# A change to a kernel

A Trainium2 kernel in raw Bass. Each change is traced through the code before it is run; then its result is given, and at the end why.

## The inputs

From the reference program:

~~~python
kernel_name = 'mk_xattn_ffn_d1_seqx_r8_d59c8d'
~~~

The reference program's inputs, by name, type and shape:

~~~text
x: float32 [64, 64, 256]
ctx_1024: float32 [64, 64, 128]
fside_BxSx2_0: float32 [64, 64, 2]
L0_xattn_Wq: float32 [256, 256]
L0_xattn_Wkv: float32 [128, 512]
L0_xattn_Wout: float32 [256, 256]
L0_xattn_bout: float32 [256]
L0_ffn_Wg: float32 [8, 256]
L0_ffn_W1: float32 [8, 176, 256]
L0_ffn_W2: float32 [8, 176, 256]
L0_ffn_W3: float32 [8, 256, 176]
~~~

## The kernel

This version passes the check below. Parts that the changes do not touch are left out, as marked.

~~~python
import math
from contextlib import ExitStack
import numpy as np
import concourse.bass as bass
from concourse import mybir
P = 128
ALU = mybir.AluOpType
ACT = mybir.ActivationFunctionType
F32 = mybir.dt.float32
FR = mybir.dt.float32r
BF16 = mybir.dt.bfloat16
I32 = mybir.dt.int32
U32 = mybir.dt.uint32
AX_X = mybir.AxisListType.X
MAGIC = 1.5 * 2.0 ** 23
EPS = 1e-5
class Turn:
    def __init__(self, i, c, u=2):
        self.i, self.c, self.u = i, c, u
    def plus(self, d):
        return Turn(self.i, self.c + d, self.u)
    def times(self, m, d=0):
        return self.i * (self.u * m) + (self.c * m + d)
    @property
    def n(self):
        return self.times(1)
    def slot(self, ring):
        return self.c % ring
    def round(self, ring):
        return self.i * (self.u // ring) + self.c // ring
    @property
    def par(self):
        return self.slot(2)
    @property
    def half(self):
        return self.round(2)
    def n_from(self, first):
        return not isinstance(self.i, int) or self.n >= first
    def within(self, end):
        return not isinstance(self.i, int) or 0 <= self.n < end
def xattn_ffn_kernel(nc, x, ctx_in, pos, Wq, Wkv, Wout, bout, Wg, W1, W2, W3, out):
    B, N, D = x.shape
    CD = ctx_in.shape[2]
    E, H, _ = W1.shape
    TOKENS = B * N
    T = TOKENS // P
    KC = D // P
    HEADS, HD = 32, 8
    RG = 4
    GH = 4
    GW = GH * HD
    TR = 4
    SCALE = float(np.float32(1.0) / np.sqrt(np.float32(HD)))
    H2 = 64
    HP = P + H2
    RC = TOKENS + P
    NBLK = 2 * TOKENS // P + E - 1
    SPARE = E - 1
    NPAIR = T + 6
    RW = D + 2
    NOWHERE = 1 << 20
    GROUPS = (12, 16, 20, 24, 28, T)
    T1, NG = GROUPS[0], len(GROUPS)
    FULL = 2 * T1 - E + 1
    UNITS = T // 2
    XOWN = 8
    assert N == 64 and P == 2 * N and T % 8 == 0 and CD == P and D == 2 * P
    x_rows = x.rearrange("b n d -> (b n) d")
    ctx_rows = ctx_in.rearrange("b n d -> (b n) d")
    out_rows = out.rearrange("b n d -> (b n) d")
    pos_rows = pos.rearrange("b n c -> (b n c)").rearrange("(t r) -> t r", t=T)
    routed = nc.dram_tensor("routed_rows", (E * RC + SPARE * P, RW), F32, kind="Internal").ap()
    results = nc.dram_tensor("result_rows", (2 * TOKENS, D), F32, kind="Internal").ap()
    with ExitStack() as es:
        def sb(name, shape, dt=F32):
            return es.enter_context(nc.sbuf_tensor(name, shape, dt))
        def sem(name):
            return es.enter_context(nc.semaphore(name))
        ps_s = es.enter_context(nc.psum_tensor("logit_banks", [P, RG * 512], F32))
        ps_qkv = es.enter_context(nc.psum_tensor("qkv_banks", [P, 1024], F32))
        ps_nd = es.enter_context(nc.psum_tensor("bank6", [P, 512], F32))
        ps_tr = es.enter_context(nc.psum_tensor("bank7", [P, 512], F32))
        banks = [ps_s[:, n * 512:(n + 1) * 512] for n in range(RG)] + [ps_qkv[:, 0:512], ps_qkv[:, 512:1024],
                                                                       ps_nd, ps_tr]
        ps_q, ps_a, ps_rank = ps_qkv[:, 0:D], ps_qkv[:, D:D + E], ps_qkv[:, D + E:D + 2 * E]
        last_ranks = ps_nd[:, D + E:D + 4 * E]
        ps_cnt = last_ranks[:, 2 * E:3 * E]
        ps_mT = ps_qkv[0:HEADS, D + 2 * E:D + 2 * E + P]
        ps_half = ps_qkv[:, D + 2 * E + P:D + 3 * E + P]
        ps_k, ps_v = ps_qkv[:, 512:768], ps_qkv[:, 768:1024]
        xres = sb("xres", [P, T, D])
        late_x = xres[:, XOWN:T, :].rearrange("p t d -> p (t d)")
        w12b = late_x[:, 0:E * D].rearrange("p (e d) -> p e d", e=E)
        w3_raw = late_x[:, E * D:E * D + KC * E * (HP + H2)].rearrange("p (c e h) -> p c e h", c=KC, e=E)
# ... lines 95 to 118 left out
        chosen = sb("chosen", [P, E], BF16)
        seen = sb("seen", [P, E], BF16)
        place = sb("place", [P, E])
        place2 = sb("place2", [P, 2, E])
        slots = sb("slots", [P, TR, 2], I32)
        ident = sb("ident", [P, P])
        tri = sb("tri", [P, P], BF16)
        ones_bf = sb("ones_bf", [P, P], BF16)
        mask32 = sb("mask32", [P, 32])
        mask = sb("mask", [P, GH])
# ... lines 129 to 151 left out
        RB = 8
# ... lines 153 to 163 left out
        row_i = sb("row_i", [1, NBLK], I32)
        cnts = sb("cnts", [P, NG, E])
        ups = sb("ups", [P, NG, E])
        half_down = sb("half_down", [P, E])
# ... lines 168 to 190 left out
        with ExitStack() as startup:
            def first(name, shape):
                return startup.enter_context(nc.sbuf_tensor(name, shape, F32))
# ... lines 194 to 199 left out
        with ExitStack() as attention:
            def early(name, shape):
                return attention.enter_context(nc.sbuf_tensor(name, shape, F32))
# ... lines 203 to 211 left out
        def kqT(t):
            return kqT_ring[t.slot(3)].rearrange("p (x n) -> p x n", x=4)
# ... lines 214 to 248 left out
        gate_x_done, gate_done = sem("gate_x_done"), sem("gate_done")
# ... lines 250 to 262 left out
        blk_in = [sem(f"blk_in{n}") for n in range(RB)]
        bT_hi, hT_hi = sem("bT_hi"), sem("hT_hi")
        bT_done, bT_sb, h_done, silu_done, gated_done, hT_done, hT_sb, y_done, y_copied = (
            sem(s) for s in ("bT_done", "bT_sb", "h_done", "silu_done", "gated_done", "hT_done", "hT_sb",
                             "y_done", "y_copied"))
        y_out = [sem(f"y_out{n}") for n in range(RB)]
        dest_done = sem("dest_done")
        gap_done, lean_done = sem("gap_done"), sem("lean_done")
        full_in, rest_in = sem("full_in"), sem("rest_in")
        wg_done, wg_sb = sem("wg_done"), sem("wg_sb")
        y_back = [sem(f"y_back{n}") for n in range(4)]
        half_done, o_done = sem("half_done"), sem("o_done")
        o_stored = [sem(f"o_stored{n}") for n in range(4)]
        N_POOL_CONST, N_DVE_CONST, N_W = 10, 11, 2
        NW12 = E * KC
        NWT = NW12 + E
        wt_banks = [banks[0], banks[1], banks[2], banks[3]]
        ps_pos = banks[3][:, 0:2 * T]
        ps_h, ps_y, ps_hT = banks[0:2], banks[2:4], banks[4:6]
        woutT, boutT = late[:, 0:512], late[:, 512:768]
        y_half = rope_a[:].rearrange("p (a d) -> p a d", a=2)
        def weight_copy(n):
            ps = wt_banks[n % 4]
            if n < NW12:
                hi = w12_hi[:, n // KC, n % KC, :]
                return hi, ps[:, 0:2 * H], [(w12_lo[:, n // KC, n % KC, :], ps[:, 0:2 * H], hi)]
            e = n - NW12
            rest = w3_hi[H2:P, e, 1, :]
            return (w3_hi[:, e].rearrange("p c d -> p (c d)"), ps[:, 0:2 * D],
                    [(w3_lo[:, e], ps[:, 0:D], w3_hi[:, e, 0, :]), (rest, ps[H2:P, D:2 * D], rest)])
        def rank_of(t):
            return ps_rank if t.n < T - 2 else last_ranks[:, (t.n - T + 2) * E:(t.n - T + 3) * E]
        def is_first(t, ahead):
            return isinstance(t.i, int) and t.c == -ahead
        def unrolled(t):
            return isinstance(t.i, int)
        JOIN = 7
        def joined(ffn_body, b):
            def do(stage, k):
                if k.within(NBLK):
                    stage(k)
            ffn_body(do, Turn(0, b, RB))
        def tile(n):
            return Turn(0, n, TR)
        block = es.enter_context(nc.Block())
        def apart(eng):
            eng.sem_inc(waits_over, 1)
        def wait_past(eng, semaphore, value):
            if not (isinstance(value, int) and value <= 0):
                eng.wait_ge(semaphore, value)
        def pipeline(body):
            def do(stage, t, *args):
                if t.within(T):
                    stage(t, *args)
            for c in range(-6, T):
                body(do, Turn(0, c, TR))
        def blocks(eng, body, first, after, prepare=None):
            def do(stage, b):
                if b.within(NBLK):
                    stage(b)
            for c in range(first, NBLK + after):
                if prepare and c > RB and c < NBLK and ((c - 2) % RB == 0 or c == FULL - 1):
                    prepare(c - 2)
                body(do, Turn(0, c, RB))
        def group_of(v):
            return min(g for g in GROUPS if g >= 2 * v + 2)
        def blocks_before(g):
            return min(2 * g + E - 1, NBLK)
        load_at = []
        for v in range(UNITS):
            ready = blocks_before(group_of(v)) + 6
            load_at.append(max(ready, load_at[-1] + 2, load_at[0] + 5 * v // 2) if load_at else ready)
        def units_loaded(c):
            return [v for v in range(UNITS) if load_at[v] == c]
        def units_combined(c):
            return [v for v in range(UNITS) if load_at[v] + 4 == c]
        def starts_group(v):
            return v == 0 or group_of(v) != group_of(v - 1)
        def pad_experts(eng, first):
            counts = [eng.alloc_register(f"count{first + n}") for n in range(E // 2)]
            eng.load(counts, cnt_i[0:1, first:first + E // 2])
            for n, reg in enumerate(counts):
                rows = eng.snap(reg, min_val=0, max_val=TOKENS)
                eng.dma_start(routed[bass.ds(rows + (first + n) * RC, P), :], pad_row[:]).then_inc(pad_in, 16)
        def upto(value):
            return min(value, T) if isinstance(value, int) else value
        def upto2(value):
            return min(value, 2 * T) if isinstance(value, int) else value
        @block.sync
        def _(sp):
            def load_tile(t):
                wait_past(sp, xb_done, t.n - 1)
                wait_past(sp, xT_done, t.n - 1)
                sp.dma_start(x_sb[:, t.par, :], x_rows[bass.ds(t.times(P), P), :]).then_inc(in_tile[t.par], 16)
                sp.dma_start(ctx_sb[:, t.par, :], ctx_rows[bass.ds(t.times(P), P), :]).then_inc(in_tile[t.par], 16)
# ... lines 358 to 382 left out
            def send_max(t):
                sp.wait_ge(mT_sb, t.n + 1)
                wait_past(sp, st_done, t.times(2))
                for r in range(RG):
                    sp.dma_start(ms[32 * r:32 * r + 1, :].rearrange("a (g n) -> a g n", n=P),
                                 mT[8 * r:8 * r + 8, t.par, :]).then_inc(ms_in, 16)
            def body(do, t):
                do(send_max, t.plus(1))
                if t.n_from(-4):
                    do(load_tile, t.plus(6))
                if t.c == 2:
                    sp.wait_ge(pool_const, N_POOL_CONST)
                load_ffn(t.c)
                if t.c == T1 + 9:
                    sp.wait_ge(full_done, 2)
                    sp.dma_start(row_i[0:1, 0:FULL], full_i[0:FULL, 0:1]).then_inc(full_in, 16)
                    sp.dma_start(exp_i[0:1, 0:FULL], full_i[0:FULL, 1:2]).then_inc(full_in, 16)
            pipeline(body)
            back = results.rearrange("(v p r) d -> v p (r d)", p=P, r=4)
            def load_block(b):
                wait_past(sp, bT_done, b.n - RB + 1)
                apart(sp)
                wait_past(sp, dest_done, b.n - RB + 1)
                apart(sp)
                row = sp.value_load(row_i[0:1, bass.ds(b.n, 1)], min_val=0, max_val=E * RC + (SPARE - 1) * P)
                sp.dma_start(xb[:, b.slot(RB), :], routed[bass.ds(row, P), :]).then_inc(blk_in[b.slot(RB)], 16)
            def load_results(v):
                if starts_group(v):
                    for n in range(RB):
                        sp.wait_ge(y_out[n], 16 * len(range(n, blocks_before(group_of(v)), RB)))
                wait_past(sp, o_done, v - 3)
                sp.dma_start(y_in[:, v % 4].rearrange("p a k d -> p (a k d)"), back[v]).then_inc(y_back[v % 4], 16)
            def store_unit(v):
                sp.wait_ge(o_done, v + 1)
                sp.dma_start(out_rows[v * 2 * P:(v + 1) * 2 * P, :].rearrange("(a p) d -> p a d", p=P), o_sb[:, v % 4])\
                    .then_inc(o_stored[v % 4], 16)
            sp.wait_ge(full_in, 32)
            for par in range(TR):
                sp.wait_ge(scattered[par], 32 * len(range(par, T1, TR)))
            def move_units(it):
                for v in units_loaded(it):
                    load_results(v)
                for v in units_combined(it - 1):
                    store_unit(v)
            for c in range(NBLK):
                if c == FULL:
                    sp.wait_ge(rest_in, 32)
                    sp.wait_ge(pad_in, 16 * E)
                    sp.wait_ge(spare_in, 16 * SPARE)
                    for par in range(TR):
                        sp.wait_ge(scattered[par], 32 * (T // TR))
                load_block(Turn(0, c, RB))
                if c == 2 * RB:
                    sp.wait_ge(cnt_i_done, 1)
                    pad_experts(sp, 0)
                    pad_experts(sp, E // 2)
                if c == FULL - 1:
                    sp.wait_ge(rest_done, 2)
                    sp.dma_start(row_i[0:1, FULL:NBLK], rest_i[FULL:NBLK, 0:1]).then_inc(rest_in, 16)
                    sp.dma_start(exp_i[0:1, FULL:NBLK], rest_i[FULL:NBLK, 1:2]).then_inc(rest_in, 16)
                move_units(c - RB - 1)
            for c in range(NBLK - RB - 1, load_at[-1] + 6):
                move_units(c)
            for u in range(4):
                sp.wait_ge(o_stored[u], 16 * (UNITS // 4))
        @block.gpsimd
        def _(pool):
            nc.gpsimd.memset(minus_half[:], -0.5).then_inc(pool_const, 1)
            nc.gpsimd.memset(ident[:], 0.0).then_inc(pool_step, 1)
            nc.gpsimd.memset(mask32[:], 1.0).then_inc(pool_step, 1)
            nc.gpsimd.memset(tri[:], 1.0).then_inc(pool_step, 1)
            nc.gpsimd.memset(pad_row[:], 0.0).then_inc(pool_step, 1)
            pool.wait_ge(pool_step, 4)
            nc.gpsimd.affine_select(out=ident[:], in_=ident[:], compare_op=ALU.not_equal, fill=1.0, base=0,
                                    pattern=[[-1, P]], channel_multiplier=1).then_inc(pool_const, 1)
            nc.gpsimd.affine_select(out=mask32[:], in_=mask32[:], compare_op=ALU.is_ge, fill=0.0, base=0,
                                    pattern=[[-4, 32]], channel_multiplier=1).then_inc(pool_step, 1)
            pool.wait_ge(pool_step, 5)
            nc.gpsimd.affine_select(out=mask32[:], in_=mask32[:], compare_op=ALU.is_ge, fill=0.0, base=3,
                                    pattern=[[4, 32]], channel_multiplier=-1).then_inc(pool_const, 1)
            nc.gpsimd.affine_select(out=tri[:], in_=tri[:], compare_op=ALU.is_gt, fill=0.0, base=0,
                                    pattern=[[1, P]], channel_multiplier=-1).then_inc(pool_const, 1)
            nc.gpsimd.iota(dest_i[:].rearrange("p (v a) k -> p v a k", a=2), [[4 * P, T // 2], [2, 2], [1, 2]], base=0,
                           channel_multiplier=4).then_inc(pool_const, 1)
            nc.gpsimd.iota(iota_ei[:], [[1, E]], base=0, channel_multiplier=0).then_inc(pool_const, 1)
# ... lines 468 to 471 left out
            def pair(t):
                j = t.c + 4
                kinds = slice(0 if t.plus(4).within(T) else 1, 2 if t.plus(-2).within(T) else 1)
                if kinds.start == 0:
                    pool.wait_ge(mv1_done, t.n + 5)
# ... lines 477 to 493 left out
            def normalise_x(t):
                pool.wait_ge(negmean_done, t.n + 1)
                wait_past(pool, xT_done, t.n - 1)
                nc.gpsimd.tensor_scalar(xn[:, t.par, :], x_sb[:, t.par, :], negmean[:, t.n, 0:1],
                                        rstd[:, t.n, 0:1], ALU.add, ALU.mult).then_inc(xn_done, 1)
            def add_bias(t):
                pool.wait_ge(w_in, 16 * N_W)
                if t.n == XOWN:
                    pool.wait_ge(wt_sb, NWT)
                nc.gpsimd.tensor_tensor(xres[:, bass.ds(t.n, 1), :].rearrange("p a d -> p (a d)"),
                                        x_sb[:, t.par, :], bout_sb[:], ALU.add).then_inc(xb_done, 1)
            def mask_keys(t):
                pool.wait_ge(kqT_sb, t.n + 1)
                wait_past(pool, s_done, t.n)
                for c in range(KC):
                    nc.gpsimd.tensor_tensor(
                        km[:, c], kqT(t)[:, KC + c].rearrange("p (b k) -> p b k", b=2).unsqueeze(2).broadcast_to(
                            [P, 2, GH, N]),
                        mask[:].unsqueeze(1).unsqueeze(3).broadcast_to([P, 2, GH, N]), ALU.mult).then_inc(km_done, 1)
            def scatter(t):
                pool.wait_ge(slot_done, t.n + 1)
                pool.wait_ge(x2c_done, t.n + 1)
                for k in range(2):
                    nc.gpsimd.indirect_dma_start(
                        routed[:, :], bass.IndirectOffsetOnAxis(ap=slots[:, t.slot(TR), k:k + 1], axis=0),
                        xs[:, t.slot(TR), k, :], None).then_inc(scattered[t.slot(TR)], 16)
            def rotate(t):
                pool.wait_ge(rope_done, t.n + 1)
                wait_past(pool, kqT_done, t.n)
                nc.gpsimd.tensor_tensor(rot, rope_a[:], rope_b, ALU.add).then_inc(rot_done, 1)
            pool.wait_ge(dve_const, N_DVE_CONST)
            def body(do, t):
                do(rotate, t.plus(2))
                if t.plus(4).within(T) or t.plus(-2).within(T):
                    pair(t)
                do(normalise_x, t.plus(4))
                do(mask_keys, t.plus(2))
                do(scatter, t.plus(-3))
                do(add_bias, t.plus(4))
            pipeline(body)
            def take_dest(b):
                pool.wait_ge(blk_in[b.slot(RB)], b.round(RB) * 16 + 16)
                wait_past(pool, y_out[b.slot(RB)], b.round(RB) * 16)
                apart(pool)
                nc.gpsimd.tensor_copy(blk_dest[:, b.slot(RB):b.slot(RB) + 1], xb[:, b.slot(RB), D:D + 1])
                nc.gpsimd.tensor_copy(blk_w[:, b.slot(RB):b.slot(RB) + 1], xb[:, b.slot(RB), D + 1:RW])\
                    .then_inc(dest_done, 1)
            def store_block(b):
                pool.wait_ge(y_copied, b.n + 1)
                pool.wait_ge(dest_done, b.n + 1)
                apart(pool)
                nc.gpsimd.indirect_dma_start(
                    results[:, :], bass.IndirectOffsetOnAxis(ap=blk_dest[:, b.slot(RB):b.slot(RB) + 1], axis=0),
                    y_sb[:, b.slot(RB), :], None, bounds_check=2 * TOKENS - 1, oob_is_err=False)\
                    .then_inc(y_out[b.slot(RB)], 16)
            def ffn_body(do, b):
                do(take_dest, b)
                do(store_block, b.plus(-2))
# ... lines 552 to 564 left out
        def _(dve):
            V = nc.vector
            def stats_of_x(t):
                dve.wait_ge(in_tile[t.par], t.half * 32 + 32)
                wait_past(dve, mv1_done, t.n)
                V.bn_stats(stats[:, 0, :], x_sb[:, t.par, :]).then_inc(stats1_done, 1)
            def mean_of_x(t):
                dve.wait_ge(stats1_done, t.n + 1)
                V.bn_aggr(mv[:, t.n, 0, :], stats[:, 0, :]).then_inc(mv1_done, 1)
# ... lines 574 to 593 left out
            def keep_gate(t):
                dve.wait_ge(std_done, t.n + 1)
                dve.wait_ge(gate_w_sb, 2)
                V.scalar_tensor_tensor(gate_x[:, t.slot(TR + 1), :], ps_a, std1[:, t.n:t.n + 1], gate_b[:],
                                       ALU.mult, ALU.add).then_inc(gate_x_done, 1)
            def peak(t):
                dve.wait_ge(s_done, t.n + 1)
                for half in range(2):
                    V.tensor_reduce(negmax[:, t.par, 16 * half:16 * half + 16],
                                    ps_s[:, 1024 * half:1024 * half + 1024].rearrange("p (h k) -> p h k", k=N),
                                    AX_X, ALU.max, negate=True).then_inc(max_done, 1)
            def invert_sums(t):
                dve.wait_ge(pv_done, t.times(2, 2))
                wait_past(dve, norm_done, t.n)
                V.reciprocal(rden[:], ps_nd[:, D:2 * D]).then_inc(rden_done, 1)
            def normalise_attn(t):
                dve.wait_ge(rden_done, t.n + 1)
                wait_past(dve, out_done, t.n)
                V.tensor_tensor(attnT[:], ps_nd[:, 0:D], rden[:], ALU.mult).then_inc(norm_done, 1)
            def row(t):
                return xres[:, bass.ds(t.n, 1), :].rearrange("p a d -> p (a d)")
            def residual(t):
                dve.wait_ge(out_done, t.n + 1)
                dve.wait_ge(xb_done, t.n + 1)
                V.tensor_tensor(row(t), ps_nd[:, 0:D], row(t), ALU.add).then_inc(x1_done, 1)
            def scores(t):
                dve.wait_ge(gate_x_done, t.n + 1)
                V.tensor_tensor(gate_s[:], ps_nd[:, D:D + E], gate_x[:, t.slot(TR + 1), :], ALU.add)\
                    .then_inc(gate_done, 1)
            def stats_of_x1(t):
                dve.wait_ge(x1_done, t.n + 1)
                wait_past(dve, mv2_done, t.n)
                V.bn_stats(stats[:, 1, :], row(t)).then_inc(stats2_done, 1)
            def mean_of_x1(t):
                dve.wait_ge(stats2_done, t.n + 1)
                V.bn_aggr(mv[:, t.n + 6, 1, :], stats[:, 1, :]).then_inc(mv2_done, 1)
            def best_scores(t):
                dve.wait_ge(gate_done, t.n + 1)
                wait_past(dve, slot_done, t.n)
                V.max(top8[:, t.n, :], gate_s[:]).then_inc(route_step, 1)
            def best_experts(t):
                dve.wait_ge(route_step, t.times(4, 1))
                V.max_index(idx8[:], top8[:, t.n, :], gate_s[:]).then_inc(route_step, 1)
            def mark_choices(t):
                dve.wait_ge(route_step, t.times(4, 2))
                V.tensor_tensor(gap[:, t.n:t.n + 1], top8[:, t.n, 1:2], top8[:, t.n, 0:1], ALU.subtract)\
                    .then_inc(gap_done, 1)
                V.tensor_tensor(onehot[:], iota_e[:].unsqueeze(1).broadcast_to([P, 2, E]),
                                idx8[:, 0:2].unsqueeze(2).broadcast_to([P, 2, E]), ALU.is_equal).then_inc(route_step, 1)
            def join_choices(t):
                dve.wait_ge(route_step, t.times(4, 3))
                wait_past(dve, rank_done, t.n)
                V.tensor_tensor(chosen[:], onehot[:, 0, :], onehot[:, 1, :], ALU.add).then_inc(top_done, 1)
            def place_tokens(t):
                dve.wait_ge(rank_done, t.n + 1)
                wait_past(dve, chosen_done, t.n)
                if t.n in GROUPS:
                    V.tensor_copy(cnts[:, GROUPS.index(t.n)], ps_half)
                V.tensor_tensor(place[:], rank_of(t), region[:], ALU.add).then_inc(rank_read, 1)
                V.tensor_tensor(seen[:], seen[:], chosen[:], ALU.add).then_inc(chosen_done, 1)
            def select_places(t):
                dve.wait_ge(rank_read, t.n + 1)
                V.tensor_tensor(place2[:], onehot[:], place[:].unsqueeze(1).broadcast_to([P, 2, E]), ALU.mult)\
                    .then_inc(route_step, 1)
            def set_slots(t):
                dve.wait_ge(route_step, t.times(4, 4))
                wait_past(dve, scattered[t.slot(TR)], t.round(TR) * 32)
                with nc.allow_low_precision(reason="sums of one row number and zeros"):
                    V.tensor_reduce(slots[:, t.slot(TR), :], place2[:], AX_X, ALU.add).then_inc(slot_done, 1)
            steps = [0]
            def step(ins):
                steps[0] += 1
                ins.then_inc(dve_step, 1)
                dve.wait_ge(dve_step, steps[0])
            V.memset(ones_row[:], 1.0).then_inc(dve_const, 1)
            V.memset(vst, 0.0).then_inc(dve_const, 1)
            V.memset(seen[:], 0.0).then_inc(dve_const, 1)
            V.memset(w3_raw[:, :, :, H:HP], 0.0).then_inc(dve_const, 1)
            V.memset(ones_bf[:], 1.0).then_inc(dve_const, 1)
            step(V.memset(ones_pair[:], 0.0))
            for par in range(2):
                for h in range(2):
                    ins = V.memset(ones_pair[64 * h:64 * h + 64, par, 16 * h + 8 * par:16 * h + 8 * par + 8], 1.0)
            ins.then_inc(dve_const, 1)
            dve.wait_ge(pool_const, N_POOL_CONST)
            V.tensor_reduce(mask[:], mask32[:].rearrange("p (a h) -> p h a", h=GH), AX_X, ALU.add)\
                .then_inc(dve_const, 1)
            step(V.tensor_copy(iota_e[:], iota_ei[:]))
            V.tensor_scalar(region[:], iota_e[:], float(RC), None, ALU.mult).then_inc(dve_const, 1)
            V.tensor_scalar(region_g[:], iota_e[:].unsqueeze(1).broadcast_to([P, NG, E]), float(RC), None, ALU.mult)\
# ... lines 684 to 692 left out
                def by_head(into, raw):
                    for c in range(2):
                        for i in range(2):
                            ins = V.tensor_copy(
                                into.rearrange("p (c r i x m) -> p c r i x m", c=2, r=RG, i=2, m=4)[:, c, :, i]
                                .rearrange("p r (y z) m -> p r y z m", y=2),
                                raw.rearrange("p (r y c z m i) -> p r y c z m i", r=RG, y=2, c=2, z=2, i=2)[
                                    :, :, :, c, :, :, i])
                    ins.then_inc(wqk_ready, 1)
# ... lines 702 to 718 left out
            def split_weights(which):
                for n in which:
                    dve.wait_ge(wt_hi, n + 1)
                    for lo, ps, hi in weight_copy(n)[2]:
                        ins = V.tensor_tensor(lo, ps, hi.bitcast(F32), ALU.subtract)
                    ins.then_inc(wt_sb, 1)
# ... lines 725 to 757 left out
            def tab(ins):
                tabs[0] += 1
                ins.then_inc(tab_step, 1)
                dve.wait_ge(tab_step, tabs[0])
            def whole(into, count, shift):
                tab(V.tensor_scalar(into, count, 1.0 / P, shift, ALU.mult, ALU.add))
                tab(V.tensor_scalar(into, into, MAGIC, None, ALU.add))
                tab(V.tensor_scalar(into, into, MAGIC, None, ALU.subtract))
            DOWN, UP = -0.5 + 0.5 / P, (P - 1) / P - 0.5 + 0.5 / P
            def full_blocks(step):
                ends = full_end[:, 1:E + 1]
                if step == 0:
                    V.memset(full_end[:, 0:1], 0.0)
                    dve.wait_ge(rank_read, T1 + 1)
                    whole(half_down[:], cnts[:, 0], DOWN)
                if step == 1:
                    tab(V.tensor_tensor_scan(ends, ones_g[:, 0:E], half_down[:], 0.0, ALU.mult, ALU.add))
# ... lines 775 to 787 left out
            def rest_blocks(step):
                flat = "p g e -> p (g e)"
                if step == 0:
                    whole(ups[:].rearrange(flat), cnts[:].rearrange(flat), UP)
                    V.tensor_copy(prior[:, 0], full_cnt[:])
                    tab(V.tensor_copy(prior[:, 1:NG], ups[:, 0:NG - 1]))
# ... lines 794 to 815 left out
            def take_counts():
                dve.wait_ge(cnt_done, 1)
                tab(V.tensor_copy(cnts[:, NG - 1], ps_cnt))
                V.tensor_copy(cnt_i[:], cnts[0:1, NG - 1]).then_inc(cnt_i_done, 1)
            def gate(b):
                dve.wait_ge(silu_done, b.n + 1)
                wait_past(dve, hT_done, b.n - 1)
                V.tensor_tensor(gated[:, b.par, 0:H], act_h[:, b.par, :], ps_h[b.par][:, H:2 * H], ALU.mult)
                V.tensor_tensor(gated[:, b.par, HP:HP + H - P], act_h[:, b.par, P:H], ps_h[b.par][:, H + P:2 * H],
                                ALU.mult).then_inc(gated_done, 1)
            def split_hT(b):
                dve.wait_ge(hT_hi, b.n + 1)
                V.tensor_tensor(h_lo[:, b.par].rearrange("p c t -> p (c t)"), ps_hT[b.par][:, 0:2 * P],
                                h_hi[:, b.par].rearrange("p c t -> p (c t)").bitcast(F32), ALU.subtract).then_inc(hT_sb, 1)
            def split_xbT(b):
                dve.wait_ge(bT_hi, b.n + 1)
                V.tensor_tensor(x_lo[:, b.par, :], ps_tr[:, 0:D], x_hi[:, b.par, :].bitcast(F32), ALU.subtract).then_inc(bT_sb, 1)
            def combine(v):
                u = v % 4
                dve.wait_ge(y_back[u], 16 * (v // 4) + 16)
                wait_past(dve, o_done, v)
                V.tensor_tensor(y_half, y_in[:, u, :, 0], xres[:, 2 * v:2 * v + 2, :], ALU.add).then_inc(half_done, 1)
                wait_past(dve, o_stored[u], 16 * (v // 4))
                dve.wait_ge(half_done, v + 1)
                V.tensor_tensor(o_sb[:, u], y_in[:, u, :, 1], y_half, ALU.add).then_inc(o_done, 1)
            def ffn_body(do, b):
                do(gate, b)
                do(split_hT, b.plus(-1))
                do(split_xbT, b.plus(2))
                if b.c == JOIN:
                    take_counts()
                rest_blocks(b.c - JOIN - 1)
                for v in units_combined(b.c):
                    combine(v)
            def route(t):
                stats_of_x1(t)
                mean_of_x1(t)
                best_scores(t)
                best_experts(t)
                mark_choices(t)
                join_choices(t)
            def seat(t):
                place_tokens(t)
                select_places(t)
                set_slots(t)
# ... lines 861 to 886 left out
        def _(act):
            S = nc.scalar
            def copy_xT(t):
                act.wait_ge(xT_done, t.n + 1)
                wait_past(act, v_done, t.n - TR + 1)
                S.activation(xT[:, t.slot(TR)], ps_tr[:, 0:3 * P], ACT.Copy).then_inc(xT_sb, 1)
            def copy_v(t):
                act.wait_ge(v_done, t.n + 1)
                wait_past(act, pv_done, t.times(2, -2))
                for c in range(2):
                    into = vst[64 * c:64 * c + 64, t.par].rearrange("p (j q) c -> p j q c", q=2)
                    for q in range(2):
                        ins = S.activation(into[:, :, q, 16 * c + 8 * q:16 * c + 8 * q + 8],
                                           ps_v[64 * c:64 * c + 64, :].rearrange(
                                               "p (j q d) -> p j q d", q=2, d=HD)[:, :, q], ACT.Copy)
                ins.then_inc(v_sb, 1)
            def copy_kqT(t):
                act.wait_ge(kqT_done, t.n + 1)
                wait_past(act, st_done, t.times(2, -4))
                S.activation(kqT_ring[t.slot(3)], ps_tr[:], ACT.Copy).then_inc(kqT_sb, 1)
            def mask_queries(t):
                act.wait_ge(kqT_sb, t.n + 1)
                wait_past(act, st_done, t.times(2, -3))
                for h in range(GH):
                    ins = S.activation(qm[:, t.par, :, :, h, :],
                                       kqT(t)[:, 0:KC].rearrange("p c (b k) -> p c b k", b=2), ACT.Copy,
                                       scale=mask[:, h:h + 1])
                ins.then_inc(qm_done, 1)
            def copy_mT(t):
                act.wait_ge(mT_done, t.n + 1)
                wait_past(act, ms_in, t.times(16 * RG, -16 * RG))
                S.activation(mT[:, t.par, :], ps_mT, ACT.Copy).then_inc(mT_sb, 1)
            def exponential(t, half):
                act.wait_ge(st_done, t.times(2, half + 1))
                wait_past(act, pv_done, t.times(2, half - 1))
                S.activation(pT[:, 1024 * half:1024 * half + 1024], ps_s[:, 1024 * half:1024 * half + 1024], ACT.Exp,
                             scale=SCALE).then_inc(exp_done, 1)
            def normalise_x1(t):
                act.wait_ge(bias_done, t.n + 1)
                wait_past(act, scattered[t.slot(TR)], t.round(TR) * 32)
                row = xres[:, bass.ds(t.n, 1), :].rearrange("p a d -> p (a d)")
                for k in range(2):
                    S.activation(xs[:, t.slot(TR), k, 0:D], row, ACT.Identity, bias=bias[:, t.n + 6, 1:2],
                                 scale=rstd[:, t.n + 6, 1:2])
                S.activation(xs[:, t.slot(TR), :, D:D + 1],
                             dest[:, bass.ds(t.n, 1), :].rearrange("p a k -> p (a k)").unsqueeze(2), ACT.Copy)
            def set_shares(t):
                act.wait_ge(gap_done, t.n + 1)
                S.activation(lean[:, t.par:t.par + 1], gap[:, t.n:t.n + 1], ACT.Tanh, scale=rstd[:, t.n + 6, 1:2])\
                    .then_inc(lean_done, 1)
                act.wait_ge(lean_done, t.n + 1)
                for k in range(2):
                    ins = S.activation(xs[:, t.slot(TR), k, D + 1:RW], lean[:, t.par:t.par + 1], ACT.Identity,
                                       bias=half_of[:, 0:1], scale=k - 0.5)
                ins.then_inc(x2c_done, 1)
            def copy_weights(which):
                for n in which:
                    if n == NW12 - 1:
                        act.wait_ge(wf3_in, 16 * KC)
                        S.activation(w3_raw[:, :, :, HP:HP + H2], w3_raw[:, :, :, P:HP], ACT.Copy).then_inc(w3_twice, 1)
                    act.wait_ge(wt_done, n + 1)
                    hi, ps, _ = weight_copy(n)
                    S.activation(hi, ps, ACT.Copy).then_inc(wt_hi, 1)
            def sines():
                act.wait_ge(rope_tables, 1)
                af = ang[:].rearrange("p a t c h -> p a t (c h)")
                S.activation(sin_t[:, :, 0, :], af[:, 0], ACT.Sin, scale=-1.0).then_inc(rope_tables, 1)
                S.activation(sin_t[:, :, 1, :], af[:, 0], ACT.Sin).then_inc(rope_tables, 1)
                S.activation(cos_t[:], af[:, 1], ACT.Sin).then_inc(rope_tables, 1)
            def copy_wg():
                act.wait_ge(wg_done, 1)
                S.activation(wq_p[:, :, D:D + E], ps_nd[:, 0:KC * E].rearrange("p (c e) -> p c e", c=KC), ACT.Copy)\
                    .then_inc(wg_sb, 1)
            def copy_gate_weights():
                act.wait_ge(wout_T, 1)
                S.activation(woutT, ps_nd[:], ACT.Copy).then_inc(wout_T_sb, 1)
                copy_weights(range(2, 4))
                act.wait_ge(bout_T, 1)
                S.activation(boutT, ps_nd[:, 0:D], ACT.Copy).then_inc(bout_T_sb, 1)
                copy_weights(range(4, 6))
                act.wait_ge(gate_w, 1)
                S.activation(wout_sb[:, :, D:D + E], ps_nd[:, D:D + 2 * E].rearrange("p (c e) -> p c e", c=KC), ACT.Copy)\
                    .then_inc(gate_w_sb, 1)
                S.activation(gate_b[:], ps_nd[:, D + 2 * E:D + 3 * E], ACT.Copy).then_inc(gate_w_sb, 1)
            act.wait_ge(dve_const, N_DVE_CONST)
            def body(do, t):
# ... lines 973 to 994 left out
            def copy_xbT(b):
                act.wait_ge(bT_done, b.n + 1)
                wait_past(act, h_done, b.n - 1)
                S.activation(x_hi[:, b.par, :], ps_tr[:, 0:D], ACT.Copy).then_inc(bT_hi, 1)
            def copy_hT(b):
                act.wait_ge(hT_done, b.n + 1)
                wait_past(act, y_done, b.n - 1)
                S.activation(h_hi[:, b.par].rearrange("p c t -> p (c t)"), ps_hT[b.par][:, 0:2 * P], ACT.Copy)\
                    .then_inc(hT_hi, 1)
            def copy_y(b):
                act.wait_ge(y_done, b.n + 1)
                wait_past(act, y_out[b.slot(RB)], b.round(RB) * 16)
                act.wait_ge(dest_done, b.n + 1)
                S.activation(y_sb[:, b.slot(RB), :], ps_y[b.par][:, 0:D], ACT.Copy,
                             scale=blk_w[:, b.slot(RB):b.slot(RB) + 1]).then_inc(y_copied, 1)
            def silu(b):
                act.wait_ge(h_done, b.n + 1)
                wait_past(act, gated_done, b.n - 1)
                S.activation(act_h[:, b.par, :], ps_h[b.par][:, 0:H], ACT.Silu).then_inc(silu_done, 1)
            def ffn_body(do, b):
                do(silu, b)
                do(copy_hT, b.plus(-1))
                do(copy_xbT, b.plus(2))
                do(copy_y, b.plus(-2))
# ... lines 1019 to 1031 left out
        def _(pe):
            M = nc.tensor
            def transpose_x(t):
                pe.wait_ge(xn_done, t.n + 1)
                pe.wait_ge(in_tile[t.par], t.half * 32 + 32)
                wait_past(pe, xT_sb, t.n)
                wait_past(pe, kqT_sb, t.n - 1)
                for c in range(KC):
                    M.transpose(ps_tr[:, c * P:(c + 1) * P], xn[:, t.par, c * P:(c + 1) * P], ident[:])
                M.transpose(ps_tr[:, D:D + P], ctx_sb[:, t.par, :], ident[:]).then_inc(xT_done, 1)
            def project_k(t):
                pe.wait_ge(xT_sb, t.n + 1)
                wait_past(pe, rope_done, t.n)
                wait_past(pe, v_sb, t.n - 2)
                M.matmul(ps_k, xT[:, t.slot(TR), D:D + P], wk_p[:], start=True, stop=True)
            def project_q(t):
                pe.wait_ge(xT_sb, t.n + 1)
                wait_past(pe, rope_done, t.n)
                wait_past(pe, gate_x_done, t.n)
                wait_past(pe, rank_read, t.n - 4)
                wait_past(pe, mT_sb, t.n - 1)
                for c in range(KC):
                    ins = M.matmul(ps_qkv[:, 0:D + E], xT[:, t.slot(TR), c * P:(c + 1) * P], wq_p[:, c, :],
                                   start=(c == 0), stop=(c == KC - 1))
                ins.then_inc(qk_done, 1)
            def project_v(t):
                pe.wait_ge(xT_sb, t.n + 1)
                wait_past(pe, v_sb, t.n)
                pe.wait_ge(rope_done, upto(t.n + 2))
                for b in range(2):
                    for c in range(2):
                        ins = M.matmul(ps_v[64 * c:64 * c + 64, b * P:(b + 1) * P],
                                       xT[:, t.slot(TR), D + 64 * b:D + 64 * b + 64], wv_p[:, c, :],
                                       start=True, stop=True)
                ins.then_inc(v_done, 1)
            def transpose_kq(t):
                pe.wait_ge(rot_done, t.n + 1)
                pe.wait_ge(xT_sb, upto(t.n + 2))
                for x in range(4):
                    ins = M.transpose(ps_tr[:, x * P:(x + 1) * P], rot[:, x * P:(x + 1) * P], ident[:])
                ins.then_inc(kqT_done, 1)
            def logits(t):
                pe.wait_ge(km_done, t.times(KC, KC))
                wait_past(pe, exp_done, t.times(2, -2))
                for b in range(2):
                    for c in range(KC):
                        for r in range(RG):
                            rows = slice(32 * r, 32 * r + 32)
                            ins = M.matmul(banks[r][64 * c:64 * c + 64, b * D:(b + 1) * D],
                                           kqT(t)[rows, c, 64 * b:64 * b + 64],
                                           km[rows, c, b].rearrange("p h k -> p (h k)"), start=True, stop=True)
                ins.then_inc(s_done, 1)
            def transpose_max(t):
                pe.wait_ge(max_done, t.times(2, 2))
                wait_past(pe, mT_sb, t.n)
                M.transpose(ps_mT, negmax[:, t.par, :], ident[:]).then_inc(mT_done, 1)
            def shifted_logits(t):
                pe.wait_ge(qm_done, t.n + 1)
                pe.wait_ge(max_done, upto2(t.times(2, 4)))
                for b in range(2):
                    for c in range(KC):
                        for r in range(RG):
                            rows = slice(32 * r, 32 * r + 32)
                            M.matmul(banks[r][64 * c:64 * c + 64, b * D:(b + 1) * D],
                                     kqT(t)[rows, KC + c, 64 * b:64 * b + 64],
                                     qm[rows, t.par, c, b].rearrange("p h k -> p (h k)"),
                                     start=(b == 0), stop=False, skip_group_check=True)
                pe.wait_ge(ms_in, t.times(16 * RG, 16 * RG))
                for r in range(RG):
                    row = slice(32 * r, 32 * r + 1)
                    for c in range(KC):
                        ins = M.matmul(banks[r][64 * c:64 * c + 64, :], ones_row[row, :],
                                       ms[row, :].rearrange("p (g c k) -> p g c k", c=KC, k=N)[:, :, c, :],
                                       start=False, stop=True, skip_group_check=True)
                    if r % 2:
                        ins.then_inc(st_done, 1)
            def attend(t, c):
                pe.wait_ge(exp_done, t.times(2, c + 1))
                if c == 0:
                    pe.wait_ge(v_sb, t.n + 1)
                    pe.wait_ge(gate_w_sb, 2)
                    wait_past(pe, x1_done, t.n)
                    wait_past(pe, gate_done, t.n)
                probs = pT.rearrange("p (r b h k) -> p r b h k", r=RG, b=2, k=N)
                for b in range(2):
                    for q in range(2):
                        for j in range(4):
                            r, y = 2 * c + j // 2, j % 2
                            M.matmul(ps_nd[32 * j:32 * j + 32, c * P + 64 * b:c * P + 64 * b + 64],
                                     vst[:, t.par, 16 * b + 4 * r + 2 * y + q, :], probs[:, r, b, 2 * y + q, :],
                                     start=(q == 0), stop=(q == 1))
                for q in range(2):
                    for j in range(4):
                        r, y = 2 * c + j // 2, j % 2
                        ins = M.matmul(ps_nd[32 * j:32 * j + 32, D + c * P:D + (c + 1) * P], ones_pair[:, q, :],
                                       probs[:, r, :, 2 * y + q, :], start=(q == 0), stop=(q == 1))
                ins.then_inc(pv_done, 1)
            def project_out(t):
                pe.wait_ge(norm_done, t.n + 1)
                for c in range(KC):
                    ins = M.matmul(ps_nd[:, 0:D + E], attnT[:, c * P:(c + 1) * P], wout_sb[:, c, :],
                                   start=(c == 0), stop=(c == KC - 1))
                ins.then_inc(out_done, 1)
            def rank(t):
                pe.wait_ge(top_done, t.n + 1)
                wait_past(pe, chosen_done, t.n)
                pe.wait_ge(mT_sb, upto(t.n + 4))
                pe.wait_ge(rope_done, upto(t.n + 5))
                pe.wait_ge(gate_x_done, upto(t.n + 5))
                if t.n in GROUPS:
                    M.matmul(ps_half, ones_bf[:], seen[:], start=True, stop=True)
                M.matmul(rank_of(t), tri[:], chosen[:], start=True, stop=False)
                M.matmul(rank_of(t), ones_bf[:], seen[:], start=False, stop=True).then_inc(rank_done, 1)
            def transpose_weights(which):
                for n in which:
                    if n < NW12:
                        pe.wait_ge(wf12_in[2 * n // NW12], 64)
                    if n == NW12:
                        pe.wait_ge(w3_twice, 1)
                    if n >= 4:
                        pe.wait_ge(wt_sb, n - 3)
                    ps = wt_banks[n % 4]
                    if n < NW12:
                        e, c = n // KC, slice(n % KC * P, n % KC * P + P)
                        M.transpose(ps[:, H - H2:3 * H - H2].rearrange("p (w h) -> p w h", w=2)[:, :, 0:H2],
                                    w12b[:, e, c], ident[:])
                        M.transpose(ps[:, 0:P], w12a[:, 0, e, c], ident[:])
                        ins = M.transpose(ps[:, H:H + P], w12a[:, 1, e, c], ident[:])
                    else:
                        e = n - NW12
                        for d in range(KC):
                            M.transpose(ps[:, d * P:(d + 1) * P], w3_raw[:, d, e, 0:P], ident[:])
                            ins = M.transpose(ps[:, D + d * P:D + (d + 1) * P],
                                              w3_raw[:, d, e, P:HP + H2], ident[:])
                    ins.then_inc(wt_done, 1)
            pe.wait_ge(pool_const, N_POOL_CONST)
            def transpose_pos():
                pe.wait_ge(pos_in, 16)
                for c in range(2):
                    ins = M.transpose(ps_pos[:, c * T:(c + 1) * T], pos_raw[:].rearrange("t (p c) -> t c p", c=2)[:, c],
                                      ident[0:T, 0:T])
                ins.then_inc(pos_T, 1)
            def transpose_wg():
                pe.wait_ge(wg_centred, 1)
                for c in range(KC):
                    ins = M.transpose(ps_nd[:, c * E:(c + 1) * E], wg_c[:, c * P:(c + 1) * P], ident[0:E, 0:E])
                ins.then_inc(wg_done, 1)
            def make_gate_weights():
                pe.wait_ge(wg_sb, 1)
                pe.wait_ge(w_in, 16 * N_W)
                for d in range(KC):
                    for f in range(KC):
                        ins = M.transpose(ps_nd[:, d * D + f * P:d * D + (f + 1) * P], wout_sb[:, f, d * P:(d + 1) * P],
                                          ident[:])
                ins.then_inc(wout_T, 1)
                transpose_weights(range(2, 4))
                pe.wait_ge(wout_T_sb, 1)
                for d in range(KC):
                    ins = M.transpose(ps_nd[:, d * P:(d + 1) * P], bout_sb[:, d * P:(d + 1) * P], ident[:])
                ins.then_inc(bout_T, 1)
                transpose_weights(range(4, 6))
                pe.wait_ge(bout_T_sb, 1)
                for f in range(KC):
                    for d in range(KC):
                        M.matmul(ps_nd[:, D + f * E:D + (f + 1) * E], woutT[:, d * D + f * P:d * D + (f + 1) * P],
                                 wq_p[:, d, D:D + E], start=(d == 0), stop=(d == KC - 1))
                for d in range(KC):
                    ins = M.matmul(ps_nd[:, D + 2 * E:D + 3 * E], boutT[:, d * P:(d + 1) * P], wq_p[:, d, D:D + E],
                                   start=(d == 0), stop=(d == KC - 1))
                ins.then_inc(gate_w, 1)
# ... lines 1202 to 1229 left out
            def count_all():
                pe.wait_ge(chosen_done, T)
                pe.wait_ge(rank_read, T)
                M.matmul(ps_cnt, ones_bf[:], seen[:], start=True, stop=True).then_inc(cnt_done, 1)
            def transpose_block(b):
                pe.wait_ge(blk_in[b.slot(RB)], b.round(RB) * 16 + 16)
                wait_past(pe, bT_sb, b.n)
                for c in range(KC):
                    ins = M.transpose(ps_tr[:, c * P:(c + 1) * P], xb[:, b.slot(RB), c * P:(c + 1) * P], ident[:])
                ins.then_inc(bT_done, 1)
            ahead = [pe.alloc_register(f"expert{n}") for n in range(RB + 2)]
            experts, first_known = [], [0]
            def load_experts(first):
                count = min(RB + 2, (FULL if first < FULL - RB else NBLK) - first)
                if first + count > FULL:
                    pe.wait_ge(rest_in, 32)
                pe.load(ahead[:count], exp_i[0:1, bass.ds(first, count)])
                first_known[0] = first if isinstance(first, int) else 0
                experts[:] = [pe.snap(r, min_val=0, max_val=E - 1) for r in ahead[:count]]
            def expert_of(b):
                return experts[b.c - first_known[0]]
            def hidden(b):
                e = expert_of(b)
                pe.wait_ge(bT_sb, b.n + 1)
                wait_past(pe, gated_done, b.n - 1)
                parts = [(x, w, c) for c in range(KC) for x, w in ((x_hi, w12_hi), (x_hi, w12_lo), (x_lo, w12_hi))]
                for n, (x, w, c) in enumerate(parts):
                    ins = M.matmul(ps_h[b.par][:, 0:2 * H], x[:, b.par, c * P:(c + 1) * P],
                                   w[:, bass.ds(e, 1), c, :].rearrange("p a h -> p (a h)"),
                                   start=(n == 0), stop=(n == len(parts) - 1))
                ins.then_inc(h_done, 1)
            def transpose_hidden(b):
                pe.wait_ge(gated_done, b.n + 1)
                wait_past(pe, hT_sb, b.n - 1)
                M.transpose(ps_hT[b.par][:, 0:P], gated[:, b.par, 0:P], ident[:])
                M.transpose(ps_hT[b.par][:, P:2 * P], gated[:, b.par, P:HP + H2], ident[:]).then_inc(hT_done, 1)
            def result(b):
                e = expert_of(b)
                pe.wait_ge(hT_sb, b.n + 1)
                wait_past(pe, y_copied, b.n - 1)
                main, rest = w3_hi[:, bass.ds(e, 1), 0, :], w3_hi[:, bass.ds(e, 1), 1, :]
                parts = [(h_hi, 0, main), (h_hi, 0, w3_lo[:, bass.ds(e, 1), :]), (h_hi, 1, rest),
                         (h_lo, 0, main), (h_lo, 1, rest)]
                for n, (h, c, w) in enumerate(parts):
                    ins = M.matmul(ps_y[b.par][:, 0:D], h[:, b.par, c, :], w.rearrange("p a d -> p (a d)"),
                                   start=(n == 0), stop=(n == len(parts) - 1))
                ins.then_inc(y_done, 1)
            def ffn_body(do, b):
                do(hidden, b)
                do(transpose_hidden, b.plus(-1))
                do(transpose_block, b.plus(2))
                do(result, b.plus(-2))
# ... lines 1282 to 1303 left out
_INS = ['x', 'ctx_1024', 'fside_BxSx2_0', 'L0_xattn_Wq', 'L0_xattn_Wkv', 'L0_xattn_Wout', 'L0_xattn_bout',
        'L0_ffn_Wg', 'L0_ffn_W1', 'L0_ffn_W2', 'L0_ffn_W3']
def kernel(**inputs):
# ... lines 1307 to 1312 left out
    for name in _INS:
        a = _np.ascontiguousarray(inputs[name])
        arrays[f"in_{name}_dram"] = a
        args.append(nc.dram_tensor(f"in_{name}_dram", a.shape, _mybir.dt.from_np(a.dtype), kind="ExternalInput").ap())
    args.append(nc.dram_tensor("out_0_dram", (64, 64, 256), _mybir.dt.float32, kind="ExternalOutput").ap())
# ... lines 1318 to 1321 left out
~~~

## The check

Each version is built for the chip and then run in the instruction-level simulator with its race detector on. The run must end, and the outputs must be finite and agree with the reference within bounds. A version can fail by a data race, a semaphore race, a deadlock, NaN or inf, wrong values, a read of memory that it has not written, or a refusal by the build. The simulator fills memory that was never written with NaN and refuses most reads of bytes that still belong to an earlier tile.

## Change 1, to the kernel above

~~~diff
--- before.py
+++ after.py
@@ -59,7 +59,7 @@
     NPAIR = T + 6
     RW = D + 2
     NOWHERE = 1 << 20
-    GROUPS = (12, 16, 20, 24, 28, T)
+    GROUPS = (14, 18, 22, 26, 30, T)
     T1, NG = GROUPS[0], len(GROUPS)
     FULL = 2 * T1 - E + 1
     UNITS = T // 2
@@ -432,7 +432,7 @@
                     for par in range(TR):
                         sp.wait_ge(scattered[par], 32 * (T // TR))
                 load_block(Turn(0, c, RB))
-                if c == 2 * RB:
+                if c == 2 * RB - 2:
                     sp.wait_ge(cnt_i_done, 1)
                     pad_experts(sp, 0)
                     pad_experts(sp, E // 2)
~~~

### Trace

1. The diff, in order.
   - `GROUPS` goes from (12,16,20,24,28,T) to (14,18,22,26,30,T). Through it `T1`, `FULL`, `cnts` indices, `blocks_before`, `load_at`, the `scattered` waits, `row_i`/`exp_i` splits and the tiles that use `ps_half` all move.
   - The SP test `c == 2 * RB` becomes `2 * RB - 2`, so the `cnt_i_done` wait and both `pad_experts` calls come after block 14, not 16.

2. Numbers: TOKENS = 4096, T = 32, RB = 8. The column layout fits E = 8, so NBLK = 71. T1 goes 12 to 14, FULL 17 to 21. NG stays 6, so no tensor grows. Fourteen tiles give 28·128 rows; at most 7 blocks are lost to partial experts, so 21 full blocks always exist.

3. Does SP count the right scatters? `32 * len(range(par, T1, TR))` is 128, 128, 96, 96. Tile 16 in slot 0 passes `set_slots` only after `scattered[0]` reaches 128, so later increments cannot stand in for tile 12's. The `full_in` DMAs move from c = 21 to 23, below the last c = 31. `full_blocks` is partly left out; its printed wait is `rank_read, T1 + 1`.

4. Can PE starve on experts? `prepare` is called at c = 10, 18, 20, 26 and every 8 after that below NBLK.
   - `load_experts(8)`: 8 < 13, count 10, end 18, no `rest_in` wait; it serves blocks 8 to 17.
   - c = 18: `load_experts(16)` has count 10, end 26 > 21, so PE waits for `rest_in` before `hidden(18)`.
   - SP sends `rest_in` after `load_block(20)`, which needs `bT_done` and `dest_done` at 13. PE has already transposed block 19 at c = 17, and Pool does not wait for `rest_in`. DVE may run its c = 17 body, one more than the old limit of 15 allows. `rest_blocks` is partly left out, but it gained two turns. No cycle appears.

5. The pads at c = 14: `cnt_i_done` comes from DVE at JOIN = 7, which needs blocks loaded only to about 9. Pad rows begin at each expert's final count, beyond scattered rows and beyond the full blocks being read. Blocks from 21 wait `pad_in, 16 * E`. This move is harmless.

6. Combining: `blocks_before(14)` = 35, so `load_at[0]` = 41. For v = 14, max(73, 76) = 76; for v = 15, 78. The old last value was 79. The last combine is at 82 against 83, so a loop long enough before is long enough now. `y_out` waits follow `blocks_before` slot by slot.

7. `ps_half` at tiles 14, 18, 22, 26: it is bank 4, columns 400 to 407. PE writes it in `rank(t)`; DVE copies it in `place_tokens(t)` before `rank_read` rises. `project_q(t+5)` waits `rank_read, t.n - 4`, just as for tile 28 before.

8. Tile 30 differs. `rank_of` returns `ps_rank` only for `t.n < T - 2` = 30; tiles 30 and 31 rank in `last_ranks`, bank 6. `ps_half` has no such switch. Old groups used it last at 28, and the T group goes to `ps_cnt` in bank 6. Now `30 in GROUPS` makes PE run `M.matmul(ps_half, ...)` and DVE copy it, both in bank 4.

9. Who else holds bank 4 then? `ps_hT` is `banks[4:6]`; even blocks put `transpose_hidden` there, ACT reads it in `copy_hT`, DVE in `split_hT`. `rank(30)` waits `top_done`, `chosen_done`, `mT_sb`, `rope_done`, `gate_x_done`: none names `hT_hi` or `hT_sb`. `transpose_hidden` waits `gated_done` and `hT_sb, b.n - 1`, never `rank_read`. Columns 0 to 255 and 400 to 407 are disjoint, yet the Trainium skill's PSUM page says two engines on one bank and quadrant collide whatever the columns.

10. Could queue order close it? If DVE issues route(30) after `split_hT(b)`, `top_done` would imply ACT's read is over; if seat(30) precedes the next even `gate`, its copy would be over too. The joined bodies that fix this order are left out. Take_counts at JOIN = 7 shows that attention's tail overlaps the first blocks.

11. Weighing: every count and wait from the new groups closes, as do the moved pads. The exposed access is the tile-30 `ps_half` pair in a bank handed to the FFN, with no direct wait on either side. The forecast is a PSUM bank conflict between PE and ACT or DVE, short of certain because the tail's order is not printed.

Verdict before the run: it fails with a data race (chance of passing: 36 in 100).

### Result

The version failed with a data race.

~~~text
PsumBankConflict: PSUM bank conflict (core 0): Activation READ(qkv_banks) and the earlier PE WRITE(qkv_banks) both use PSUM bank 4, partitions 0-31, and nothing orders them: the earlier instruction is PE instruction #3541 and engine Activation is only synchronized with PE instructions through #3538.
Prior Instruction I-13144 :  PE Matmult wait:S[gate_x_done]>=32 out=[dt.float32@qkv_banks_set+400:[[1024, 128], [1, 8]]] in=[dt.bfloat16@seen_set:[[8, 128], [1, 8]], dt.bfloat16@ones_bf_set:[[128, 128], [1, 128]]] start_tensor_calc=True stop_tensor_calc=True tile_size=(128, 128) tile_position=(0, 0) 
Current Instruction I-7458 : ACT Activation wait:S[hT_done]>=1 out=[dt.float32r@h_hi_set:[[512, 128], [1, 256]]] in=[dt.float32@qkv_banks_set:[[1024, 128], [1, 256]], 0, 1, 0] func=ActivationFunctionType.Copy  update:S[hT_hi]++1
~~~

## Trying a fix

Steps 8 and 9 found it: PE #3541 (I-13144, `gate_x_done` >= 32) is tile 30's `ps_half` matmul at `qkv_banks` column 400, and I-7458 is `copy_hT(0)` reading columns 0 to 255 of bank 4, ordered only through #3538. Tile 30's count belongs in bank 6.

~~~diff
--- before.py
+++ after.py
@@ -293,4 +293,6 @@
         def rank_of(t):
             return ps_rank if t.n < T - 2 else last_ranks[:, (t.n - T + 2) * E:(t.n - T + 3) * E]
+        def counts_of(t):
+            return ps_half if t.n < T - 2 else ps_cnt
         def is_first(t, ahead):
             return isinstance(t.i, int) and t.c == -ahead
@@ -649,5 +651,5 @@
                 wait_past(dve, chosen_done, t.n)
                 if t.n in GROUPS:
-                    V.tensor_copy(cnts[:, GROUPS.index(t.n)], ps_half)
+                    V.tensor_copy(cnts[:, GROUPS.index(t.n)], counts_of(t))
                 V.tensor_tensor(place[:], rank_of(t), region[:], ALU.add).then_inc(rank_read, 1)
                 V.tensor_tensor(seen[:], seen[:], chosen[:], ALU.add).then_inc(chosen_done, 1)
@@ -1140,5 +1142,5 @@
                 pe.wait_ge(gate_x_done, upto(t.n + 5))
                 if t.n in GROUPS:
-                    M.matmul(ps_half, ones_bf[:], seen[:], start=True, stop=True)
+                    M.matmul(counts_of(t), ones_bf[:], seen[:], start=True, stop=True)
                 M.matmul(rank_of(t), tri[:], chosen[:], start=True, stop=False)
                 M.matmul(rank_of(t), ones_bf[:], seen[:], start=False, stop=True).then_inc(rank_done, 1)
~~~

Tile 30's count joins its ranks in bank 6, which the FFN leaves alone. `ps_cnt` is free until `count_all`, whose `chosen_done` wait for T puts it after DVE's copy; `rank(31)` also waits for `chosen_done` 31. The count matmul follows the same waits as the rank matmuls that already used bank 6. The remaining risk is a second fault in left-out block arithmetic or tail order, such as `full_blocks` or `rest_blocks` timing. Chance of passing: 85 in 100.

The patched version passed the check.

The run confirms that tile 30's count is safe in `ps_cnt`, in bank 6, and that no second fault stood behind the conflict. Both edited uses ran together, so neither is proven alone, and the patched version was not run on a chip. The patch cures the fault: it moves the access, adds no wait, and gives up neither the new groups nor the moved pads. That the FFN leaves bank 6 alone can be read in the printed stages only.

## Why change 1 failed

The message's bank rule decides: two engines need an order between them on one bank even where their columns are disjoint. The Trainium skill's PSUM page agrees: TensorE writing while ScalarE reads one bank and quadrant raises `PSUM_COLLISION`, so a chip would be exposed too (not run).

Before the change the last `ps_half` group was tile 28. The exact order that protected it is in left-out lines.

The trace in hindsight. Steps 8 and 9 decided it, and both hold.

Step 4 is false in "one more than the old limit of 15": body 17 is two more. Step 7 is false in "just as for tile 28 before": `project_q` of tile 33 does not exist, as T is 32; old tile 24 is the right comparison.

Step 10 rested on left-out joined bodies and left the order open; the message settles that nothing orders the ACT read with the matmul. It does not test the DVE copy against FFN accesses. Steps 3 to 6 raised no fault, and the patched version keeps the new groups and the moved pads.

To carry over. When a change to a tile-index list moves a PSUM write to a later tile, check which engines use that bank by then and whether something orders their accesses with the write and with the read of its result. A useful sign is whether neighbouring writes of the same tile were already redirected, as `rank_of` does for the last two tiles.
